# A change to a kernel

A Trainium2 kernel in Tile. Each change is traced through the code before it is run; then its result is given, and at the end why.

## The inputs

The reference program's inputs, by name, type and shape:

~~~text
L0_attn_x: float32 [2, 2048, 256]
L0_attn_Wq: float32 [256, 256]
L0_attn_Wk: float32 [256, 256]
L0_attn_Wv: float32 [256, 512]
L0_attn_Wg: float32 [256, 512]
L0_attn_Wgk1: float32 [256, 16]
L0_attn_Wgk2: float32 [16, 256]
L0_attn_bgk2: float32 [256]
L0_attn_Wo: float32 [512, 256]
L0_attn_g_norm_weight: float32 [128]
L0_ffn_Wr: float32 [256, 8]
L0_ffn_W1: float32 [8, 256, 384]
L0_ffn_W2: float32 [8, 384, 256]
L0_ffn_W3: float32 [8, 256, 384]
L1_attn_ln_gamma: float32 [256]
L1_attn_ln_beta: float32 [256]
L1_attn_W_in: float32 [256, 1024]
L1_attn_conv_w: float32 [512, 1, 4]
L1_attn_conv_b: float32 [512]
L1_attn_A_log: float32 [16]
L1_attn_B_mat: float32 [16, 512]
L1_attn_C_mat: float32 [512, 16]
L1_attn_D_vec: float32 [512]
L1_attn_Wd: float32 [512, 512]
L1_attn_bd: float32 [512]
L1_attn_W_out: float32 [512, 256]
L1_ffn_Wq: float32 [2048, 256]
L1_ffn_keys: float32 [8, 128, 2, 128]
L1_ffn_W_in: float32 [512, 256]
L1_ffn_W_out: float32 [256, 512]
L1_ffn_in_a: float32 [4096, 256]
L1_ffn_in_b: float32 [4096, 512]
L1_ffn_out_a: float32 [4096, 512]
L1_ffn_out_b: float32 [4096, 256]
L2_attn_W_ret: float32 [256, 256]
L2_attn_b_ret: float32 [256]
L2_attn_ln1_scale: float32 [256]
L2_attn_ln1_bias: float32 [256]
L2_attn_W1: float32 [256, 1024]
L2_attn_b1: float32 [1024]
L2_attn_W2: float32 [1024, 256]
L2_attn_b2: float32 [256]
L2_attn_ln2_scale: float32 [256]
L2_attn_ln2_bias: float32 [256]
L2_ffn_k0: bool [512, 1024]
L2_ffn_k1: bool [1024, 1024]
L2_ffn_k2: bool [1024, 256]
L2_ffn_s0: float32 []
L2_ffn_s1: float32 []
L2_ffn_s2: float32 []
L3_attn_q_proj_weight: float32 [256, 256]
L3_attn_k_proj_weight: float32 [256, 256]
L3_attn_v_proj_weight: float32 [256, 256]
L3_attn_o_proj_weight: float32 [256, 256]
L3_ffn_theta: float32 [256, 256]
L3_ffn_phi: float32 [256, 256]
L3_ffn_theta_noise: float32 [256, 256]
L3_ffn_phi_noise: float32 [256, 256]
~~~

## The kernel

This version passes the check below. Parts that the changes do not touch are left out, as marked.

~~~python
from contextlib import ExitStack
import concourse.bass as bass
import concourse.tile as tile
from concourse import mybir
from concourse._compat import with_exitstack
F32 = mybir.dt.float32
U32 = mybir.dt.uint32
U8 = mybir.dt.uint8
BF16 = mybir.dt.bfloat16
AF = mybir.ActivationFunctionType
ALU = mybir.AluOpType
AX = mybir.AxisListType
P = 128
B, S, D = 2, 2048, 256
T = B * S
NT = T // P
EPS = 1e-5
LEVELS = (64, 32, 16, 8, 4, 2, 1)
NEG = -1e30
TINY = 2.0 ** -116
SLOT = 2048
PP = {}
# ... lines 23 to 27 left out
NPP = _at
ROW = {}
# ... lines 30 to 34 left out
NROW = _at
CST = {"ident": 0, "maskq": 128, "maskk": 256, "sel": 384, "one16": 512, "iota8": 513}
NCST = 521
class Ctx:
    pass
def mm(nc, out, pairs):
    n = len(pairs)
    for i, (lhsT, rhs) in enumerate(pairs):
        nc.tensor.matmul(out, lhsT, rhs, start=(i == 0), stop=(i == n - 1))
def norm(g, pool, src, dst, nt):
    nc = g.nc
    st = pool.tile([P, nt, 6], F32, name="ln_st", tag="ln_st")
    mv = pool.tile([P, nt, 2], F32, name="ln_mv", tag="ln_mv")
# ... lines 48 to 50 left out
    rs = pool.tile([P, nt], F32, name="ln_rs", tag="ln_rs")
    nc.scalar.activation(rs, mv[:, :, 1], AF.Sqrt, bias=g.eps)
    nc.vector.reciprocal(rs, rs)
    for i in range(nt):
        nc.vector.tensor_scalar(dst[:, i, :], src[:, i, :], mv[:, i, 0:1], rs[:, i : i + 1],
                                ALU.subtract, ALU.mult)
def turn(g, src, dst, nt, scale=None, bias=None):
    nc = g.nc
    for c in range(2):
        ps = g.psum()
        for i in range(nt):
            nc.tensor.transpose(ps[:, i * P : (i + 1) * P], src[:, i, c * P : (c + 1) * P], g.ident)
        if scale is not None:
            nc.vector.tensor_scalar(dst[:, c, :], ps[:, : nt * P], scale[:, c : c + 1],
                                    bias[:, c : c + 1], ALU.mult, ALU.add)
# ... lines 66 to 69 left out
def wload(g, name, cols, src):
    t = g.w.tile([P, SLOT], F32, name=name, tag="w")
    g.nc.sync.dma_start(t[:, :cols], src)
    return t
def layer0_attn(g, tc, a):
    nc = g.nc
    TB = 256
    nch = TB // P
    with ExitStack() as es:
        wp = es.enter_context(tc.tile_pool(name="gla1", bufs=1))
        wk = es.enter_context(tc.tile_pool(name="gla2", bufs=2))
# ... lines 81 to 84 left out
        gk1 = wp.tile([P, 2, 16], F32, name="gk1")
        nc.sync.dma_start(gk1, a["l0_gk1"])
        gk2 = wp.tile([17, 256], F32, name="gk2")
        nc.sync.dma_start(gk2, a["l0_gk2"])
        lm = wp.tile([P, 7 * 64 + P], U8, name="lm")
        nc.sync.dma_start(lm, a["cst8"])
        cm = wp.tile([P, 2 * TB], F32, name="cm")
# ... lines 92 to 95 left out
        for i in range(2):
            t = wp.tile([P, 2, 2 * nch, P], F32, name=f"AT{i}")
            nc.gpsimd.memset(t, 0.0)
            ATs.append(t)
        for b in range(B):
            St = wk.tile([P, 2, P], F32, name="St", tag="St", bufs=4)
            nc.vector.memset(St, 0.0)
            for blk in range(S // TB):
                tok = b * S + blk * TB
                ti = tok // P
                AT = ATs[blk % 2]
# ... lines 107 to 109 left out
                qT = wk.tile([P, 2, TB], F32, name="qT", tag="qT")
                kT = wk.tile([P, 2, TB], F32, name="kT", tag="kT")
# ... lines 112 to 120 left out
                v = wp.tile([P, nch, 512], F32, name="v", tag="v", bufs=1)
                sg = wp.tile([P, nch, 512], F32, name="sg", tag="sg", bufs=1)
# ... lines 123 to 133 left out
                z1 = wk.tile([17, TB], F32, name="z1", tag="z1")
# ... lines 135 to 139 left out
                la = wk.tile([P, 2 * TB], F32, name="la", tag="la", bufs=1)
                nc.scalar.activation(la, pz, AF.Abs)
                nc.scalar.activation(la, la, AF.Exp, scale=-1.0)
                lr = wk.tile([P, 2 * TB], F32, name="lr", tag="E")
# ... lines 144 to 148 left out
                G = wk.tile([P, 2 * TB], F32, name="G", tag="G")
                nc.vector.tensor_tensor_scan(G, cm, la, 0.0, ALU.mult, ALU.add)
                eG = wk.tile([P, 2, TB], F32, name="eG", tag="eG")
                nc.scalar.activation(eG.rearrange("p c n -> p (c n)"), G, AF.Exp, scale=1.0 / 16)
                qh = wk.tile([P, 2, TB], F32, name="qh", tag="qh")
                nc.vector.tensor_tensor(qh, qT, eG, ALU.mult)
                kh = wk.tile([P, 2, TB], F32, name="kh", tag="kh", bufs=1)
# ... lines 156 to 165 left out
                ks = wk.tile([P, 2, nch, P], F32, name="ks", tag="ks", bufs=1)
# ... lines 167 to 177 left out
                for i in range(nch):
                    Sn = wk.tile([P, 2, P], F32, name="St", tag="St", bufs=4)
# ... lines 180 to 186 left out
                for li, m in enumerate(LEVELS):
# ... lines 188 to 190 left out
                    E = wk.tile([P, 2 * TB], F32, name="E", tag="E")
# ... lines 192 to 195 left out
                    qt = wk.tile([P, TB], F32, name="qt", tag="qt")
# ... lines 197 to 224 left out
                o = wk.tile([P, nch, 4, P], F32, name="o", tag="o", bufs=1)
                for i in range(nch):
                    for r in range(2):
                        ps = g.psum()
                        for c in range(2):
                            h = 2 * c + r
                            nc.tensor.matmul(ps[:, c * P : (c + 1) * P], AT[:, r, c * nch + i, :],
                                             v[:, i, h * P : (h + 1) * P], start=True, stop=False)
                            nc.tensor.matmul(ps[:, c * P : (c + 1) * P],
                                             qh[r * 64 : (r + 1) * 64, c, i * P : (i + 1) * P],
                                             states[i][r * 64 : (r + 1) * 64, c, :], start=False, stop=True)
                        nc.scalar.copy(o[:, i].rearrange("p (c r) d -> p c r d", r=2)[:, :, r, :],
                                       ps[:, : 2 * P].rearrange("p (c d) -> p c d", c=2))
                o3 = o.rearrange("p i h d -> p (i h) d")
                sq = wk.tile([P, 4 * nch, P], F32, name="sq", tag="sq", bufs=1)
                nc.gpsimd.tensor_tensor(sq, o3, o3, ALU.mult)
                rr = wk.tile([P, 4 * nch], F32, name="rr", tag="rr")
# ... lines 242 to 247 left out
                for i in range(nch):
# ... lines 249 to 251 left out
                    oT = wk.tile([P, 4, P], F32, name="oT", tag="oT")
# ... lines 253 to 256 left out
def first_norm(g, pool, ti):
    xn = pool.tile([P, 4, D], F32, name="xn0", tag="xn0", bufs=1)
    norm(g, pool, g.x[:, ti : ti + 4, :], xn, 4)
    turn(g, xn, g.xT[:, :, ti * P : (ti + 4) * P], 4)
def layer0_moe(g, tc, a):
    nc = g.nc
    TB = 512
    NB = T // TB
    with ExitStack() as es:
        wp = es.enter_context(tc.tile_pool(name="moe1", bufs=1))
        wk = es.enter_context(tc.tile_pool(name="moe2", bufs=2))
        wr = wp.tile([P, 2, 8], F32, name="wr")
        nc.sync.dma_start(wr, a["l0_wr"])
        top = wp.tile([P, NT, 8], F32, name="top")
        idx = wp.tile([P, NT, 8], U32, name="idx")
# ... lines 272 to 279 left out
        e = wp.tile([P, NT], F32, name="e")
        nc.vector.tensor_tensor(e, top[:, :, 1], top[:, :, 0], ALU.subtract)
        nc.scalar.activation(e, e, AF.Exp)
        w1 = wp.tile([P, NT], F32, name="w1")
        nc.vector.tensor_scalar(w1, e, 1.0, None, ALU.add)
        nc.vector.reciprocal(w1, w1)
        nc.vector.tensor_tensor(e, e, w1, ALU.mult)
        fi = wp.tile([P, NT, 2], F32, name="fi")
        nc.vector.tensor_copy(fi, idx[:, :, 0:2])
        iota = g.cst[:, CST["iota8"] : CST["iota8"] + 8].unsqueeze(1).to_broadcast([P, NT, 8])
        comb = wp.tile([P, NT, 8], F32, name="comb")
        c2 = wp.tile([P, NT, 8], F32, name="c2")
# ... lines 292 to 295 left out
        for ex in range(8):
            w13 = wload(g, f"w13_{ex}", 1536, a["l0_w13"][ex])[:, :1536].rearrange("p (k n) -> p k n", k=2)
            w2 = wload(g, f"w2_{ex}", 768, a["l0_w2"][ex])[:, :768].rearrange("p (k n) -> p k n", k=3)
            for n in range(NB):
                xt = g.xT[:, :, n * TB : (n + 1) * TB]
                act = wk.tile([P, 3, TB], F32, name="act", tag="act")
# ... lines 302 to 319 left out
def layer1(g, tc, a):
    nc = g.nc
    TB = 256
    nt = TB // P
    with ExitStack() as es:
        wp = es.enter_context(tc.tile_pool(name="l1a", bufs=1))
        wk = es.enter_context(tc.tile_pool(name="l1b", bufs=1))
        bt = wp.tile([P, 4, 16], F32, name="bt")
        nc.sync.dma_start(bt, a["l1_bt"])
        ct = wp.tile([16, 512], F32, name="ct")
        nc.sync.dma_start(ct, a["l1_ct"])
        na = wp.tile([16, 1], F32, name="na")
        nc.sync.dma_start(na, a["l1_alog"])
        nc.scalar.activation(na, na, AF.Exp)
        nc.vector.tensor_scalar(na, na, -1.0, None, ALU.mult)
        inv = wp.tile([P, 16], F32, name="inv")
        nc.vector.memset(inv, 1.0 / 512)
# ... lines 337 to 345 left out
        def pcol(name, i=0):
            return pp[:, PP[name] + i : PP[name] + i + 1]
        for b in range(B):
            prev_xr = prev_hs = None
            for blk in range(S // TB):
                tok = b * S + blk * TB
# ... lines 352 to 354 left out
                xn = wk.tile([P, nt, D], F32, name="xn1", tag="xn1", bufs=2)
                norm(g, wk, xb, xn, nt)
                turn(g, xn, xt, nt)
                hn = wk.tile([P, nt, D], F32, name="hn", tag="hn")
                norm(g, wk, xn, hn, nt)
                hT = wk.tile([P, 2, TB], F32, name="hT", tag="hT")
                turn(g, hn, hT, nt, pp[:, PP["gamma"] : PP["gamma"] + 2], pp[:, PP["beta"] : PP["beta"] + 2])
                xr = wk.tile([P, 4, TB + 3], F32, name="xr", tag="xr", bufs=2)
                if prev_xr is None:
                    nc.gpsimd.memset(xr[:, :, 0:3], 0.0)
                else:
                    nc.gpsimd.tensor_copy(xr[:, :, 0:3], prev_xr[:, :, TB : TB + 3])
                prev_xr = xr
                sgt = wk.tile([P, 4, TB], F32, name="sgt", tag="sgt")
# ... lines 369 to 379 left out
                xs = wk.tile([P, 4, TB], F32, name="xs", tag="xs")
# ... lines 381 to 388 left out
                sp = wk.tile([P, 4, TB], F32, name="sp", tag="sp")
                la = wk.tile([P, 4, TB], F32, name="la1", tag="la1")
# ... lines 391 to 402 left out
                lb = wk.tile([P, 4, TB], F32, name="lb", tag="lb")
# ... lines 404 to 411 left out
                dl = wk.tile([16, TB], F32, name="dl", tag="dl")
                nc.scalar.copy(dl, pd[0:16, 0:TB])
                dA = wk.tile([16, TB], F32, name="dA", tag="dA")
                nc.scalar.activation(dA, pd[0:16, 0:TB], AF.Exp, scale=na)
                nc.vector.tensor_tensor(dl, dl, pb[0:16, 0:TB], ALU.mult)
                hs = wk.tile([16, TB], F32, name="hs", tag="hs", bufs=2)
                nc.vector.tensor_tensor_scan(hs, dA, dl, 0.0 if prev_hs is None else prev_hs[:, TB - 1 : TB],
                                             ALU.mult, ALU.add)
                prev_hs = hs
# ... lines 421 to 436 left out
def layer1_ffn(g, a, wk, xn, xt, xb, wq, keys, fwi, fwo, nt, TB):
    nc = g.nc
    mx = wk.tile([P, 16, nt, 8], F32, name="mx", tag="mx")
    ix = wk.tile([P, 16, nt, 8], U32, name="ix", tag="ix")
    for m2 in range(8):
# ... lines 442 to 446 left out
        qm = wk.tile([P, 2, TB], F32, name="qm", tag="qm", bufs=2)
# ... lines 448 to 456 left out
    gate = wk.tile([P, 8, nt], F32, name="gate", tag="gate")
    nc.vector.tensor_tensor(gate, mx[:, 0:8, :, 0], mx[:, 8:16, :, 0], ALU.add)
    nc.vector.tensor_scalar(gate, gate, 0.0, None, ALU.max)
    fx = wk.tile([P, 16, nt], F32, name="fx", tag="fx")
    nc.vector.tensor_copy(fx, ix[:, :, :, 0])
    nc.vector.scalar_tensor_tensor(fx[:, 0:8, :], fx[:, 0:8, :], 128.0, fx[:, 8:16, :], ALU.mult, ALU.add)
    ind = wk.tile([P, 8, nt], U32, name="ind", tag="ind", bufs=2)
    nc.vector.tensor_scalar(ind, fx[:, 0:8, :], 4095.0, None, ALU.min)
    for j in range(nt):
        tt = slice(j * P, (j + 1) * P)
        hid = g.psum()
        mm(nc, hid, [(xt[:, k, tt], fwi[:, k, :]) for k in range(2)])
        hs = wk.tile([P, 512], F32, name="hid", tag="hid", bufs=2)
        lin = wk.tile([P, 8], F32, name="lin", tag="lin", bufs=2)
        scr = wk.tile([P, 512], F32, name="scr", tag="scr")
        for h in range(8):
            G = wk.tile([P, 768], F32, name="G1", tag="G1", bufs=5)
            nc.gpsimd.indirect_dma_start(G, None, a["tab_in"], bass.IndirectOffsetOnAxis(ap=ind[:, h, j : j + 1], axis=0))
            nc.vector.tensor_tensor_reduce(scr[:, 0:D], xn[:, j, :], G[:, 0:D], gate[:, h, j : j + 1], 0.0,
                                           ALU.mult, ALU.add, lin[:, h : h + 1])
# ... lines 477 to 482 left out
        hT = wk.tile([P, 4, P], F32, name="hgT", tag="hgT")
# ... lines 484 to 487 left out
        lout = wk.tile([P, 8], F32, name="lout", tag="lout", bufs=2)
        for h in range(8):
            G = wk.tile([P, 768], F32, name="G1", tag="G1", bufs=5)
            nc.gpsimd.indirect_dma_start(G, None, a["tab_out"], bass.IndirectOffsetOnAxis(ap=ind[:, h, j : j + 1], axis=0))
            nc.vector.tensor_tensor_reduce(scr, hs, G[:, 0:512], gate[:, h, j : j + 1], 0.0,
                                           ALU.mult, ALU.add, lout[:, h : h + 1])
            nc.vector.scalar_tensor_tensor(xb[:, j, :], G[:, 512:768], lout[:, h : h + 1], xb[:, j, :],
                                           ALU.mult, ALU.add)
def layer2_attn(g, tc, a):
    nc = g.nc
    TB = 512
    nt = 4
    def row(name):
        return g.rows[:, ROW[name] : ROW[name] + D].unsqueeze(1).to_broadcast([P, nt, D])
    def pcol(name, i):
        return g.pp[:, PP[name] + i : PP[name] + i + 1]
    with ExitStack() as es:
        wk = es.enter_context(tc.tile_pool(name="l2a", bufs=1))
        wr = wload(g, "l2_wr", 512, a["l2_wr"])[:, :512].rearrange("p (k n) -> p k n", k=2)
        w1 = wload(g, "l2_w1", 2048, a["l2_w1"]).rearrange("p (k n) -> p k n", k=2)
        w2 = wload(g, "l2_w2", 2048, a["l2_w2"]).rearrange("p (k n) -> p k n", k=8)
        half = wk.tile([P, TB], F32, name="half")
        nc.vector.memset(half, 0.5)
        for b in range(B):
            prev = None
            for blk in range(S // TB):
                tok = b * S + blk * TB
                ti = tok // P
                xb = g.x[:, ti : ti + nt, :]
                xt = g.xT[:, :, tok : tok + TB]
                xn = wk.tile([P, nt, D], F32, name="xn2", tag="xn2")
                norm(g, wk, xb, xn, nt)
                turn(g, xn, xt, nt)
                ret = wk.tile([P, 2, TB], F32, name="ret", tag="ret", bufs=2)
                for c in range(2):
                    ps = g.psum()
                    mm(nc, ps, [(wr[:, k, c * P : (c + 1) * P], xt[:, k, :]) for k in range(2)])
                    sig = wk.tile([P, TB], F32, name="sig", tag="sig")
                    nc.scalar.activation(sig, ps, AF.Sigmoid, bias=pcol("b_ret", c))
                    nc.vector.tensor_tensor_scan(ret[:, c, :], sig, half,
                                                 0.0 if prev is None else prev[:, c, TB - 1 : TB],
                                                 ALU.add, ALU.mult)
                prev = ret
                for i2 in range(2):
                    ps = g.psum()
                    for i in range(2):
                        for c in range(2):
                            ii = 2 * i2 + i
                            nc.tensor.transpose(ps[:, i * D + c * P : i * D + (c + 1) * P],
                                                ret[:, c, ii * P : (ii + 1) * P], g.ident)
                    xv = xn[:, 2 * i2 : 2 * i2 + 2, :].rearrange("p i d -> p (i d)")
                    nc.vector.tensor_tensor(xv, xv, ps, ALU.add)
                h = wk.tile([P, nt, D], F32, name="h2", tag="h2")
                norm(g, wk, xn, h, nt)
                nc.gpsimd.tensor_tensor(h, h, row("ln1s"), ALU.mult)
                nc.gpsimd.tensor_tensor(h, h, row("ln1b"), ALU.add)
                hT = wk.tile([P, 2, TB], F32, name="hT2", tag="hT2")
                turn(g, h, hT, nt)
                f = wk.tile([P, 8, TB], F32, name="f2", tag="f2")
                for m in range(8):
                    ps = g.psum()
                    mm(nc, ps, [(w1[:, k, m * P : (m + 1) * P], hT[:, k, :]) for k in range(2)])
                    nc.scalar.activation(f[:, m, :], ps, AF.Gelu_apprx_tanh, bias=pcol("b1", m))
                nc.gpsimd.tensor_tensor(h, h, row("b2"), ALU.add)
                for i2 in range(2):
                    ps = g.psum()
                    for i in range(2):
                        ii = 2 * i2 + i
                        mm(nc, ps[:, i * D : (i + 1) * D],
                           [(f[:, m, ii * P : (ii + 1) * P], w2[:, m, :]) for m in range(8)])
                    hv = h[:, 2 * i2 : 2 * i2 + 2, :].rearrange("p i d -> p (i d)")
                    nc.vector.tensor_tensor(hv, hv, ps, ALU.add)
                norm(g, wk, h, xn, nt)
                nc.gpsimd.tensor_tensor(xn, xn, row("ln2s"), ALU.mult)
                nc.gpsimd.tensor_tensor(xb, xb, row("ln2b"), ALU.add)
                nc.gpsimd.tensor_tensor(xb, xb, xn, ALU.add)
def layer2_ffn(g, tc, a):
    nc = g.nc
    TB = 512
    with ExitStack() as es:
        wk = es.enter_context(tc.tile_pool(name="l2b", bufs=1))
        w0 = g.w.tile([P, SLOT], F32, name="l2_k0w", tag="w")
        kb = wk.tile([P, 2, 2048], U8, name="kb", tag="kb", bufs=2)
        nc.sync.dma_start(kb, a["l2_k0"])
        nc.vector.tensor_tensor(w0, kb[:, 0, :], kb[:, 1, :], ALU.subtract)
        nc.vector.tensor_scalar(w0, w0, 2.0, None, ALU.mult)
        w0 = w0.rearrange("p (k n) -> p k n", k=2)
        wsl = []
        for q in range(5):
            t = g.w.tile([P, SLOT], F32, name=f"l2_k{q}w", tag="w")
            kc = wk.tile([P, 2, 2048], U8, name="kb", tag="kb", bufs=2)
            nc.sync.dma_start(kc[:, 0, :], a["l2_k12"][q])
            nc.vector.tensor_scalar(t, kc[:, 0, :], 2.0, -1.0, ALU.mult, ALU.add)
            wsl.append(t)
        w1 = [wsl[k // 2][:, (k % 2) * 1024 : (k % 2 + 1) * 1024] for k in range(8)]
        w2 = wsl[4].rearrange("p (k n) -> p k n", k=8)
        s0 = ROW["s"]
        s2x = wk.tile([P, 2], F32, name="s2x")
        nc.vector.tensor_scalar(s2x, g.rows[:, s0 : s0 + 2], 2.0, None, ALU.mult)
        for n in range(T // TB):
            xt = g.xT[:, :, n * TB : (n + 1) * TB]
            h1 = wk.tile([P, 8, TB], F32, name="h1", tag="h1")
            for m in range(8):
                ps = g.psum()
                mm(nc, ps, [(w0[:, k, m * P : (m + 1) * P], xt[:, k, :]) for k in range(2)])
                if m % 2:
                    nc.vector.tensor_scalar(h1[:, m, :], ps, s2x[:, 0:1], 0.0, ALU.mult, ALU.max)
                else:
                    nc.scalar.activation(h1[:, m, :], ps, AF.Relu, scale=s2x[:, 0:1])
            h2 = wk.tile([P, 8, TB], F32, name="h2b", tag="h2b")
            for m in range(8):
                ps = g.psum()
                mm(nc, ps, [(w1[k][:, m * P : (m + 1) * P], h1[:, k, :]) for k in range(8)])
                if m % 2:
                    nc.vector.tensor_scalar(h2[:, m, :], ps, s2x[:, 1:2], 0.0, ALU.mult, ALU.max)
                else:
                    nc.scalar.activation(h2[:, m, :], ps, AF.Relu, scale=s2x[:, 1:2])
            for i2 in range(2):
                ps = g.psum()
                for i in range(2):
                    ii = 2 * i2 + i
                    mm(nc, ps[:, i * D : (i + 1) * D],
                       [(h2[:, m, ii * P : (ii + 1) * P], w2[:, m, :]) for m in range(8)])
                t0 = 4 * n + 2 * i2
                xv = g.x[:, t0 : t0 + 2, :].rearrange("p i d -> p (i d)")
                nc.vector.scalar_tensor_tensor(xv, ps, g.rows[:, s0 + 2 : s0 + 3], xv, ALU.mult, ALU.add)
def polar_weights(g, pool, a, cs):
    nc = g.nc
    th = pool.tile([P, 4, 512], F32, name="th")
    nc.sync.dma_start(th, a["l3_th"])
    an = pool.tile([P, 2, 512], F32, name="an")
    n = pool.tile([P, 2, 512], F32, name="an_n")
    nc.vector.tensor_tensor(an[:, 0, :], th[:, 0, :], th[:, 1, :], ALU.add)
    nc.vector.tensor_tensor(an[:, 1, :], th[:, 2, :], th[:, 3, :], ALU.add)
    nc.vector.tensor_scalar(n[:, 0, :], an[:, 0, :], 0.15915494309189535, 0.25, ALU.mult, ALU.add)
    nc.vector.tensor_scalar(n[:, 1, :], an[:, 1, :], 0.15915494309189535, None, ALU.mult)
    nc.vector.tensor_scalar(n, n, 12582912.0, None, ALU.add)
    nc.vector.tensor_scalar(n, n, 12582912.0, None, ALU.subtract)
    for c in (6.28125, 0.0019350051879882812, 3.019916050561733e-07):
        nc.vector.scalar_tensor_tensor(an, n, -c, an, ALU.mult, ALU.add)
    nc.vector.tensor_scalar(an[:, 0, :], an[:, 0, :], 1.5707963267948966, None, ALU.add)
    nc.vector.tensor_scalar(an, an, 3.1415925, -3.1415925, ALU.min, ALU.max)
    for w in range(2):
        nc.scalar.activation(cs[:, :, w * D : (w + 1) * D], an[:, w, :].rearrange("p (k n) -> p k n", k=2), AF.Sin)
def layer3_ffn(g, tc, a):
    nc = g.nc
    with ExitStack() as es:
        wk = es.enter_context(tc.tile_pool(name="l3f", bufs=2))
        cs = wk.tile([P, 2, 512], F32, name="cs", bufs=1)
        with tc.tile_pool(name="l3p", bufs=1) as pw:
            polar_weights(g, pw, a, cs)
        for n in range(NT // 4):
            xb = g.x[:, 4 * n : 4 * n + 4, :]
            xn = wk.tile([P, 4, D], F32, name="xn3", tag="xn3")
            norm(g, wk, xb, xn, 4)
            turn(g, xn, g.xT[:, :, n * 512 : (n + 1) * 512], 4)
            r = wk.tile([P, 4, D], F32, name="r3", tag="r3")
            for i in range(4):
                t = 4 * n + i
                ps = g.psum()
                mm(nc, ps, [(g.xT[:, k, t * P : (t + 1) * P], cs[:, k, :]) for k in range(2)])
                sq = wk.tile([P, 2, D], F32, name="sq3", tag="sq3")
                nc.scalar.activation(sq.rearrange("p w d -> p (w d)"), ps, AF.Square)
                nc.vector.scalar_tensor_tensor(r[:, i, :], sq[:, 0, :], TINY, sq[:, 1, :], ALU.max, ALU.add)
            nc.scalar.activation(r, r, AF.Sqrt)
            nc.gpsimd.tensor_tensor(xb, xb, r, ALU.add)
def layer3_attn(g, tc, a, out):
    nc = g.nc
    NQ = S // P
    with ExitStack() as es:
        wk = es.enter_context(tc.tile_pool(name="l3a", bufs=2))
        pst = es.enter_context(tc.tile_pool(name="l3s", bufs=3, space=bass.MemoryType.PSUM))
        psa = es.enter_context(tc.tile_pool(name="l3v", bufs=2, space=bass.MemoryType.PSUM))
        wqk = g.w3a.rearrange("p (k n) -> p k n", k=2)
        wv = g.w3b[:, 0:1024].rearrange("p (k n) -> p k n", k=2)
        wo = g.w3b[:, 1024:2048].rearrange("p (h n) -> p h n", h=4)
        sel = g.cst[:, CST["sel"] : CST["sel"] + P]
        one16 = g.cst[:, CST["one16"] : CST["one16"] + 1]
        idb = wk.tile([P, P], BF16, name="idb", bufs=1)
        nc.vector.tensor_copy(idb, g.ident)
        mkb = wk.tile([P, P], BF16, name="mkb", bufs=1)
        nc.vector.tensor_copy(mkb, g.cst[:, CST["maskq"] : CST["maskq"] + P])
        vvs, mns = [], []
        for i in range(2):
            vv = wk.tile([P, NQ, P], F32, name=f"vv3_{i}", bufs=1)
            nc.gpsimd.memset(vv, 0.0)
            nc.gpsimd.memset(vv.rearrange("p t (j e) -> p t j e", e=32)[:, :, :, 16:17], 1.0)
            vvs.append(vv)
            mn = wk.tile([P, 4, P], F32, name=f"mn{i}", bufs=1)
            nc.gpsimd.memset(mn, 0.0)
            mns.append(mn)
        def s_tile():
            return pst.tile([P, 2, 512], F32, name="ps_s", tag="s")
        def v_tile():
            return psa.tile([P, 512], F32, name="ps_v", tag="v")
        def row(j):
            return slice(32 * j, 32 * j + 32)
        class Group:
            pass
        def project(n8):
            G = Group()
            G.b, G.hg = n8 // 4, n8 % 4
            G.qT = wk.tile([P, S], F32, name="qT3", tag="qT3")
            G.kT = wk.tile([P, S], F32, name="kT3", tag="kT3")
            G.vv = vvs[n8 % 2]
            pieces = []
            def qk(n, w, k, st):
                def go():
                    dst = G.kT if w else G.qT
                    if k == 0:
                        st["ps"] = v_tile()
                    c = w * 512 + G.hg * P
                    nc.tensor.matmul(st["ps"], wqk[:, k, c : c + P],
                                     g.xT[:, k, G.b * S + n * 512 : G.b * S + (n + 1) * 512],
                                     start=(k == 0), stop=(k == 1))
                    if k == 1:
                        nc.scalar.activation(dst[:, n * 512 : (n + 1) * 512], st["ps"], AF.Identity,
                                             bias=one16 if w else 0.0)
                return go
            def val(n, i, st):
                def go():
                    if i == 0:
                        st["ps"] = v_tile()
                    t0 = G.b * S + (4 * n + i) * P
                    mm(nc, st["ps"][:, i * P : (i + 1) * P],
                       [(g.xT[:, k, t0 : t0 + P], wv[:, k, G.hg * P : (G.hg + 1) * P]) for k in range(2)])
                    if i == 3:
                        nc.scalar.copy(
                            G.vv[:, 4 * n : 4 * n + 4, :].rearrange("p t (j e) -> p (t j) e", e=32)[:, :, 0:16],
                            st["ps"].rearrange("p (u e) -> p u e", e=32)[:, :, 0:16])
                return go
            for n in range(4):
                for w in range(2):
                    st = {}
                    pieces += [qk(n, w, 0, st), qk(n, w, 1, st)]
            for n in range(4):
                st = {}
                pieces += [val(n, i, st) for i in range(4)]
            return G, pieces
        def greatest(G, fill):
            mp = wk.tile([P, NQ, 4, 4], F32, name="mp", tag="mp")
            nc.gpsimd.memset(mp, -NEG)
            late = []
            for qi in range(NQ):
                nk = (qi + 1) * P
                for ch in range((nk + 511) // 512):
                    k0 = ch * 512
                    w = min(512, nk - k0)
                    last = k0 + w == nk
                    two = [s_tile(), s_tile()]
                    for j in range(4):
                        nc.tensor.matmul(two[j // 2][:, j % 2, 0:w], G.qT[row(j), qi * P : (qi + 1) * P],
                                         G.kT[row(j), k0 : k0 + w], start=True, stop=not last)
                    if last:
                        for j in range(4):
                            nc.tensor.matmul(two[j // 2][:, j % 2, w - P : w], idb, mkb, start=False, stop=True)
                    for jp in range(2):
                        nc.vector.tensor_reduce(mp[:, qi, 2 * jp : 2 * jp + 2, ch], two[jp][:, :, 0:w],
                                                AX.X, ALU.max, negate=True)
                    if late:
                        late.pop(0)()
                    if fill:
                        fill.pop(0)()
                if qi % 4 == 3:
                    late += fold(G, mp, qi // 4)
            for f in late + fill:
                f()
            fill.clear()
        def fold(G, mp, n):
            mn = mns[n % 2]
            st = {}
            def one():
                nc.vector.tensor_reduce(mn.rearrange("p t (j e) -> p t j e", e=32)[:, :, :, 16],
                                        mp[:, 4 * n : 4 * n + 4], AX.X, ALU.min)
            def two():
                st["ps"] = v_tile()
                for i in range(4):
                    nc.tensor.transpose(st["ps"][:, i * P : (i + 1) * P], mn[:, i, :], g.ident)
            def three():
                qv = G.qT[:, n * 512 : (n + 1) * 512]
                nc.vector.tensor_tensor(qv, qv, st["ps"], ALU.add)
            return [one, two, three]
        def weigh(G, av, pts, kt, c0, first, last):
            for j in range(4):
                nc.tensor.matmul(av[row(j), c0:512], G.vv[:, kt, row(j)], pts[j // 2][:, j % 2, c0:512],
                                 start=first, stop=last)
        def divide(G, qb, av, out_pieces, direct):
            sv = wk.tile([P, 512], F32, name="sv", tag="sv", bufs=5)
            nc.vector.tensor_copy(sv, av)
            st = {}
            def sums():
                st["ps"] = v_tile()
                mm(nc, st["ps"], [(sel, sv)])
                rv = wk.tile([P, 512], F32, name="rv", tag="rv")
                nc.vector.reciprocal(rv, st["ps"])
                nc.vector.tensor_tensor(sv, sv, rv, ALU.mult)
            t0 = G.b * NQ + 4 * qb
            def prod(i2):
                def go():
                    ps = v_tile()
                    for i in range(2):
                        ii = 2 * i2 + i
                        mm(nc, ps[:, i * D : (i + 1) * D], [(sv[:, ii * P : (ii + 1) * P], wo[:, G.hg, :])])
                    xv = g.x[:, t0 + 2 * i2 : t0 + 2 * i2 + 2, :].rearrange("p i d -> p (i d)")
                    if direct:
                        nc.vector.tensor_tensor(xv, xv, ps, ALU.add)
                    else:
                        yo = wk.tile([P, 512], F32, name="yo", tag="yo")
                        nc.scalar.copy(yo, ps)
                        nc.gpsimd.tensor_tensor(xv, xv, yo, ALU.add)
                    if G.hg == 3 and i2 == 1:
                        nc.sync.dma_start(out[:, t0 : t0 + 4, :], g.x[:, t0 : t0 + 4, :])
                return go
            out_pieces += [prod(0), prod(1)]
            return sums
        def exponentials(G, direct):
            outs = []
            units = [(qb, kt, n == 0, n == 4 * qb + 3)
                     for qb in range(4)
                     for n, kt in enumerate(list(range(4 * qb, 4 * qb + 4)) + list(range(4 * qb)))]
            held, late, av = None, [], None
            for qb, kt, first, last in units:
                c0 = max(0, kt - 4 * qb) * P
                two = [s_tile(), s_tile()]
                for j in range(4):
                    nc.tensor.matmul(two[j // 2][:, j % 2, c0:512], G.kT[row(j), kt * P : (kt + 1) * P],
                                     G.qT[row(j), qb * 512 + c0 : (qb + 1) * 512], start=True, stop=True)
                pts = []
                for jp in range(2):
                    pt = wk.tile([P, 2, 512], F32, name="pt", tag="pt", bufs=6)
                    nc.scalar.activation(pt[:, :, c0:512], two[jp][:, :, c0:512], AF.Exp, scale=0.25)
                    if kt >= 4 * qb:
                        nc.gpsimd.affine_select(pt[:, :, c0 : c0 + P], pt[:, :, c0 : c0 + P],
                                                pattern=[[0, 2], [1, P]], compare_op=ALU.is_ge, fill=0.0,
                                                base=0, channel_multiplier=-1)
                    pts.append(pt)
                if held:
                    held()
                if late:
                    late.pop(0)()
                def held(qb=qb, pts=pts, kt=kt, c0=c0, first=first, last=last):
                    nonlocal av
                    if first:
                        av = v_tile()
                    weigh(G, av, pts, kt, c0, first, last)
                    if last:
                        late.append(divide(G, qb, av, outs, direct))
                if first and direct and qb:
                    late += outs
                    outs.clear()
            held()
            return late, outs
        with tc.manual_schedule():
            G, pieces = project(0)
            for f in pieces:
                f()
            fill = []
            for n8 in range(8):
                nxt = None
                if n8 < 7:
                    nxt, pieces = project(n8 + 1)
                    fill = fill + pieces
                greatest(G, fill)
                late, outs = exponentials(G, n8 == 7)
                fill = late + outs
                G = nxt
            for f in fill:
                f()
@with_exitstack
def four_layers(ctx: ExitStack, tc: tile.TileContext, a, out):
    nc = tc.nc
    g = Ctx()
    g.nc = nc
    keep = ctx.enter_context(tc.tile_pool(name="keep", bufs=1))
    g.cst = keep.tile([P, NCST], F32, name="cst")
    nc.sync.dma_start(g.cst, a["cst"])
    g.ident = g.cst[:, 0:P]
    g.x = keep.tile([P, NT, D], F32, name="x")
    g.xT = keep.tile([P, 2, T], F32, name="xT")
    xin = a["x"].rearrange("b (n p) d -> p (b n) d", p=P)
    for n in range(8):
        nc.scalar.dma_start(g.x[:, 4 * n : 4 * n + 4, :], xin[:, 4 * n : 4 * n + 4, :])
    g.rows = keep.tile([P, NROW], F32, name="rows")
    nc.scalar.dma_start(g.rows, a["rows"].to_broadcast([P, NROW]))
    g.pp = keep.tile([P, NPP], F32, name="pp")
    nc.scalar.dma_start(g.pp, a["pp"])
    g.eps = keep.tile([P, 1], F32, name="eps")
    nc.vector.memset(g.eps, EPS)
    g.one = keep.tile([P, 1], F32, name="one")
    nc.vector.memset(g.one, 1.0)
    with tc.tile_pool(name="pm", bufs=8, space=bass.MemoryType.PSUM) as pm:
        g.psum = lambda: pm.tile([P, 512], F32, name="ps_m", tag="m")
        with tc.tile_pool(name="w", bufs=7) as g.w:
            layer0_attn(g, tc, a)
            layer0_moe(g, tc, a)
            layer1(g, tc, a)
            layer2_attn(g, tc, a)
            layer2_ffn(g, tc, a)
        w3 = ctx.enter_context(tc.tile_pool(name="w3", bufs=1))
        g.w3a = w3.tile([P, 2048], F32, name="w3a")
        nc.sync.dma_start(g.w3a, a["l3_wqk"])
        g.w3b = w3.tile([P, 2048], F32, name="w3b")
        nc.sync.dma_start(g.w3b, a["l3_wvo"])
        layer3_ffn(g, tc, a)
    layer3_attn(g, tc, a, out.rearrange("b (n p) d -> p (b n) d", p=P))
def _layout(v):
    import numpy as np
    def km(w):
        k, n = w.shape
        return np.ascontiguousarray(w.reshape(k // P, P, n).transpose(1, 0, 2).reshape(P, -1))
    def cat(*ws):
        return np.concatenate(ws, axis=1)
    def pc(x):
        return x.reshape(-1, P).T
    def heads(w):
        o = np.zeros((w.shape[0], 16, 32), w.dtype)
        o[:, :, :16] = w.reshape(w.shape[0], 16, 16)
        return o.reshape(w.shape[0], 512)
    f = np.float32
    i = np.arange(P)
    cst = np.zeros((P, NCST), f)
    cst[:, 0:128] = np.eye(P, dtype=f)
    cst[:, 128:256] = np.where(i[None, :] > i[:, None], f(NEG), f(0))
    cst[:, 256:384] = np.where(i[:, None] > i[None, :], f(NEG), f(0))
    cst[:, 384:512] = i[:, None] == 32 * (i[None, :] // 32) + 16
    cst[:, 512] = i % 32 == 16
    cst[:, 513:521] = np.arange(8)
    cst8 = np.zeros((P, 7 * 64 + P), bool)
    for n, m in enumerate(LEVELS):
        c = np.arange(64)
        cst8[:, n * 64 : (n + 1) * 64] = (i[:, None] // (2 * m) == c[None, :] // m) & (i[:, None] % (2 * m) < m)
    cst8[:, 7 * 64 :] = np.eye(P, dtype=bool)
    d = {"x": v["L0_attn_x"], "cst": cst, "cst8": cst8}
    d["l0_wA"] = km(cat(v["L0_attn_Wq"], v["L0_attn_Wk"], v["L0_attn_Wv"]))
    d["l0_wB"] = cat(km(v["L0_attn_Wg"]), km(v["L0_attn_Wo"]))
    d["l0_gk1"] = km(v["L0_attn_Wgk1"]).reshape(P, 2, 16)
    d["l0_gk2"] = np.concatenate([v["L0_attn_Wgk2"], v["L0_attn_bgk2"][None]], axis=0)
    d["l0_wr"] = km(v["L0_ffn_Wr"]).reshape(P, 2, 8)
    d["l0_w13"] = np.stack([km(cat(v["L0_ffn_W1"][e], v["L0_ffn_W3"][e])) for e in range(8)])
    d["l0_w2"] = np.stack([km(v["L0_ffn_W2"][e]) for e in range(8)])
    d["l1_wi"] = km(v["L1_attn_W_in"])
    d["l1_wd"] = km(v["L1_attn_Wd"])
    d["l1_wc"] = cat(km(v["L1_attn_W_out"]), km(v["L1_ffn_W_in"].T))
    d["l1_bt"] = km(v["L1_attn_B_mat"].T).reshape(P, 4, 16)
    d["l1_ct"] = v["L1_attn_C_mat"].T
    d["l1_alog"] = v["L1_attn_A_log"].reshape(16, 1)
    wq = v["L1_ffn_Wq"].T
    d["l1_wq"] = np.stack([km(wq[:, :1024]), km(wq[:, 1024:])])
    d["l1_keys"] = v["L1_ffn_keys"].transpose(3, 2, 0, 1).reshape(P, -1)
    d["l1_fwo"] = km(v["L1_ffn_W_out"].T)
    d["tab_in"] = cat(v["L1_ffn_in_a"], v["L1_ffn_in_b"])
    d["tab_out"] = cat(v["L1_ffn_out_a"], v["L1_ffn_out_b"])
    d["l2_wr"] = km(v["L2_attn_W_ret"])
    d["l2_w1"] = km(v["L2_attn_W1"])
    d["l2_w2"] = km(v["L2_attn_W2"])
    k0, k1, k2 = (v[f"L2_ffn_k{n}"] for n in range(3))
    d["l2_k0"] = np.stack([km(k0[:256]), km(k0[256:])], axis=1)
    d["l2_k12"] = np.stack([km(k1[256 * q : 256 * (q + 1)]) for q in range(4)] + [km(k2)])
    d["l3_wqk"] = km(cat(heads(v["L3_attn_q_proj_weight"].T), heads(v["L3_attn_k_proj_weight"].T)))
    d["l3_wvo"] = cat(km(heads(v["L3_attn_v_proj_weight"].T)), km(heads(v["L3_attn_o_proj_weight"]).T))
    d["l3_th"] = np.stack([km(v["L3_ffn_" + n]) for n in ("theta", "theta_noise", "phi", "phi_noise")], axis=1)
    d["pp"] = cat(pc(v["L1_attn_ln_gamma"]), pc(v["L1_attn_ln_beta"]),
                  v["L1_attn_conv_w"].reshape(4, P, 4).transpose(1, 0, 2).reshape(P, 16),
                  pc(v["L1_attn_conv_b"]), pc(v["L1_attn_D_vec"]), pc(v["L1_attn_bd"]),
                  pc(v["L2_attn_b_ret"]), pc(v["L2_attn_b1"]))
    d["rows"] = np.concatenate(
        [v["L0_attn_g_norm_weight"], v["L2_attn_ln1_scale"], v["L2_attn_ln1_bias"], v["L2_attn_b2"],
         v["L2_attn_ln2_scale"], v["L2_attn_ln2_bias"]]
        + [np.reshape(v[f"L2_ffn_s{n}"], (1,)) for n in range(3)])[None]
    return {n: np.ascontiguousarray(x) for n, x in d.items()}
def _build(arrays):
    import concourse.bacc as bacc
    nc = bacc.Bacc("TRN2", target_bir_lowering=False, num_devices=1)
    a = {n: nc.dram_tensor(f"in_{n}", x.shape, mybir.dt.from_np(x.dtype), kind="ExternalInput").ap()
         for n, x in arrays.items()}
    out = nc.dram_tensor("out_0", (B, S, D), F32, kind="ExternalOutput").ap()
    with tile.TileContext(nc) as tc:
        four_layers(tc, a, out)
    return nc
def kernel(**inputs):
    import numpy as np
    from concourse.bass_utils import run_bass_kernel_spmd
    arrays = _layout({n: np.asarray(x) for n, x in inputs.items()})
    nc = _build(arrays)
    r = run_bass_kernel_spmd(nc, [{f"in_{n}": x for n, x in arrays.items()}], core_ids=[0])
    return r.results[0]["out_0"]
~~~

## The check

Each version is built for the chip and then run in the instruction-level simulator with its race detector on. The run must end, and the outputs must be finite and agree with the reference within bounds. A version can fail by a data race, a semaphore race, a deadlock, NaN or inf, wrong values, a read of memory that it has not written, or a refusal by the build. The simulator fills memory that was never written with NaN and refuses most reads of bytes that still belong to an earlier tile. Tile gives a tile its slot at its first write; tiles of one tag take their slots in the order in which the code first writes them, while other ready work may be reordered; a deadlock over slots is found when the kernel is built.

## Change 1, to the kernel above

~~~diff
--- before.py
+++ after.py
@@ -703,6 +703,7 @@
                     if k == 1:
                         nc.scalar.activation(dst[:, n * 512 : (n + 1) * 512], st["ps"], AF.Identity,
                                              bias=one16 if w else 0.0)
+                go.goes_on = k == 1
                 return go
             def val(n, i, st):
                 def go():
@@ -715,6 +716,7 @@
                         nc.scalar.copy(
                             G.vv[:, 4 * n : 4 * n + 4, :].rearrange("p t (j e) -> p (t j) e", e=32)[:, :, 0:16],
                             st["ps"].rearrange("p (u e) -> p u e", e=32)[:, :, 0:16])
+                go.goes_on = i > 0
                 return go
             for n in range(4):
                 for w in range(2):
@@ -750,9 +752,9 @@
                         fill.pop(0)()
                 if qi % 4 == 3:
                     late += fold(G, mp, qi // 4)
-            for f in late + fill:
-                f()
-            fill.clear()
+            while fill and getattr(fill[0], "goes_on", False):
+                fill.pop(0)()
+            return late + fill
         def fold(G, mp, n):
             mn = mns[n % 2]
             st = {}
@@ -800,12 +802,12 @@
                 return go
             out_pieces += [prod(0), prod(1)]
             return sums
-        def exponentials(G, direct):
+        def exponentials(G, late, direct):
             outs = []
             units = [(qb, kt, n == 0, n == 4 * qb + 3)
                      for qb in range(4)
                      for n, kt in enumerate(list(range(4 * qb, 4 * qb + 4)) + list(range(4 * qb)))]
-            held, late, av = None, [], None
+            held = av = None
             for qb, kt, first, last in units:
                 c0 = max(0, kt - 4 * qb) * P
                 two = [s_tile(), s_tile()]
@@ -847,8 +849,8 @@
                 if n8 < 7:
                     nxt, pieces = project(n8 + 1)
                     fill = fill + pieces
-                greatest(G, fill)
-                late, outs = exponentials(G, n8 == 7)
+                late = greatest(G, fill)
+                late, outs = exponentials(G, late, n8 == 7)
                 fill = late + outs
                 G = nxt
             for f in fill:
~~~

### Trace

1. The diff, hunk by hunk.
- Hunk 1: `go.goes_on = k == 1` marks a `qk` closure. No tile is touched.
- Hunk 2: `go.goes_on = i > 0` marks a `val` closure. No tile is touched.
- Hunk 3: `greatest` no longer runs `late + fill` and clears `fill`. It runs leading pieces marked `goes_on`, then returns `late + fill`. This moves pieces that touch `mp`, `mns`, `G.qT` and PSUM tag "v" (2 slots).
- Hunk 4: `exponentials` takes `late` as a parameter, and `held = av = None` replaces the triple.
- Hunk 5: the caller passes the returned list on.

2. Python scoping. `held` uses `nonlocal av`, and `av` is still bound in `exponentials` by `held = av = None`. `late` is a parameter, so `late.append(...)` inside `held` closes over it and `late += outs` rebinds a local. `getattr(fill[0], "goes_on", False)` covers `sums`, `prod` and fold closures, which carry no attribute. Each attribute is set in the body of `qk` or `val` before `return go`. The names all resolve.

3. How many pieces can be left when `greatest` ends? Chunk trips are (qi+1)*128/512 rounded up: 4 trips for qi 0-3, 8 for qi 4-7, 12 for qi 8-11, 16 for qi 12-15, so 40 in all. `project` gives 8*2 = 16 `qk` pieces plus 4*4 = 16 `val` pieces, 32 in all.
- n8=0: `fill` has 32. All are popped by trip 32.
- n8=1: `fill` is `late + outs` from the exponentials plus 32. That prefix is counted in step 4.

4. What does `exponentials` return? There are 4+8+12+16 = 40 units. `late` starts as fold(3)'s `[one, two, three]`, popped at units 0, 1 and 2. `held` of unit 3 (last of qb 0) runs in unit 4, appends `sums` and it is popped at once. The same happens at units 12 and 24. The final `held()` appends the fourth `sums`, which stays. With `direct` false, `outs` holds 8 `prod` pieces. The return is 1 + 8 = 9, so `fill` at n8=1..6 is 9 + 32 = 41.

5. So 40 trips leave one piece at n8=1..6: the last, `val(3, 3, st)`. Its `goes_on` is `3 > 0`, true, so the `while` pops and runs it before the return. Could the next group's `vv` miss its tail? No: that piece does the final matmul pair and the `nc.scalar.copy` into `G.vv[:, 12:16]`, before group n8+1 is read. At n8=7 only 9 pieces exist and all go. The returned list is therefore exactly fold(3)'s three closures in every group.

6. Could an earlier fold be pending as well? fold(2) is appended after qi=11; qi=12 alone has 4 trips and pops all three. fold(0) and fold(1) are likewise followed by 8 and 12 trips. Only fold(3) crosses the boundary.

7. Does any unit read `G.qT` block 3 before `three` adds the negated maximum? `three` writes `G.qT[:, 1536:2048]` at unit 2. Units read `G.qT[row(j), qb * 512 + c0 : (qb + 1) * 512]`: units 0-3 read 0..511, units 4-11 read 512..1023, units 12-23 read 1024..1535, and unit 24 is the first to read 1536 and up. Blocks 0, 1 and 2 were folded inside `greatest`. The write comes 22 units before its first reader in program order, and Tile adds the read-after-write wait. The score matmuls of `greatest` that read the unfolded block 3 all precede unit 0, so the in-place add waits for them, not the reverse.

8. Is `mp` intact when `one` runs late? `one` reads `mp[:, 12:16]`, and its last chunk reductions were emitted at qi=15. Chunks never computed hold `-NEG` = 1e30 from the memset; for qi 12-15 all four chunks exist. The next `mp` is allocated in the next `greatest`, on another slot of a pool with bufs=2, and `one` is already emitted. `mns[1]` is read by `two` at unit 1 and next rewritten by fold(1) of the following group. Both are later in order.

9. PSUM tag "v", two slots, under the new interleaving. Unit 0: `held` is None and `one` takes no tile. Unit 1: `held` of unit 0 takes `av`, first written by `weigh`; then `two` takes the second slot for four transposes. Would a third tile be wanted while both live? Unit 2: `held` only accumulates into `av`, then `three` reads `st["ps"]`, the last use of the second slot. Unit 3: nothing is pending. Unit 4: `divide` copies `av` to `sv`, then `sums` takes a tile; the slot from `two` is already free after `three`. Unit 5 takes the new `av`, with the slot of the old `av` released by the copy. At most two live tiles exist at any point.

10. Did an open `val` tile cross into the exponentials, which would make three with `av` and `two`? Step 5 shows that the only leftover closes its tile before the return. An open `qk` tile would need at least 17 leftover pieces, and there is one at most.

11. In-order wait cycle across engines: `two` on TensorE at unit 1 waits for `one` on VectorE, issued at unit 0. `one` needs the reductions of `greatest`, whose matmuls precede it on TensorE. `three` on VectorE waits for the transposes before it. The "s" tiles (3 slots) of unit 2 need the activations of unit 0 and unit 1, which depend on earlier score matmuls. Every wait points backwards in program order, so none closes a cycle.

12. Last group, `direct` true. Unit 4: `sums` is appended and popped, then `late += outs` adds two `prod` pieces, popped at units 5 and 6 beside the live `av`, each opening and closing one tile. Would fold(3) delay `sums` past a `prod`? It is gone by unit 2, and the list is first in, first out anyway. After the end, `fill` is `[sums, prod, prod]`, run by the closing loop; `prod(1)` still issues the output DMA for qb 3.

13. `sv` slots, bufs=5: four live from one group. Their `prod` pieces are the first nine in the next `fill`, drained by trip 9, before new `sv` tiles. `qT3`/`kT3`, bufs=2: `project(n8+1)` writes slots last read in `exponentials` of group n8-1, before the current `greatest`.

14. Operands and the PSUM rule: the transposes, the VectorE add with one PSUM input and the reduction are unchanged instructions. The Trainium skill's PSUM page says that two engines must not share a bank and quadrant at once. `av` and the fold tile are separate one-bank tiles, and live tiles never share a bank. The transposes accumulate nothing, and the open `av` group keeps its own `has_written` bits.

15. Weighing: no fault was met. The riskiest new access is fold(3)'s `three`, which rewrites `G.qT` block 3 inside the exponentials; `late.pop(0)()` at unit 2 closes it against the first read at unit 24. The second is the lone leftover `val`, closed by the `while` on `goes_on`. The forecast is that this version builds, ends and agrees with the reference.

Verdict before the run: it passes the check (chance of passing: 95 in 100).

### Result

The version passed the check. It also gave the right result on a Trainium2 chip.

## Why change 1 passed

A near version deadlocked:

~~~text
DeadlockException: Deadlock detected!
Tile ps_v_21842 (needed by I-21843, InstMatmult from kernel.py::763) is waiting for a slot of tag 'v' of pool 'l3v' (bufs=2); all of that tag's slots are held by ps_v_21785, ps_v_21837.
If the tiles on a line above must be live at the same time, raise bufs= for their tag or give some of them another tag.
  line 969, in kernel: nc = _build(arrays)
  line 962, in _build: with tile.TileContext(nc) as tc:
~~~

From that version to this one:

~~~diff
--- before.py
+++ after.py
@@ -704,4 +704,5 @@
                         nc.scalar.activation(dst[:, n * 512 : (n + 1) * 512], st["ps"], AF.Identity,
                                              bias=one16 if w else 0.0)
+                go.goes_on = k == 1
                 return go
             def val(n, i, st):
@@ -716,4 +717,5 @@
                             G.vv[:, 4 * n : 4 * n + 4, :].rearrange("p t (j e) -> p (t j) e", e=32)[:, :, 0:16],
                             st["ps"].rearrange("p (u e) -> p u e", e=32)[:, :, 0:16])
+                go.goes_on = i > 0
                 return go
             for n in range(4):
@@ -751,4 +753,6 @@
                 if qi % 4 == 3:
                     late += fold(G, mp, qi // 4)
+            while fill and getattr(fill[0], "goes_on", False):
+                fill.pop(0)()
             return late + fill
         def fold(G, mp, n):
~~~

PSUM tag "v" of `psa` has `bufs=2`, and that is where this change could most easily have broken. Filled groups with `n8` 1 to 6 start `greatest` with 9 + 32 = 41 pieces and pop one in each of 40 trips. The leftover is `val(3, 3, st)`, the piece that ends the use of a tile opened by `val(3, 0, st)`. In this version `go.goes_on = i > 0` marks it, and `while fill and getattr(fill[0], "goes_on", False):` runs it before `exponentials`.

The near version lacks these lines. There the list handed on is `[one, two, three, val(3, 3)]`. At unit 1 `held` opens `av` beside the unfinished value tile, then `two` wants a third slot. The piece that would release the value tile stands behind `two`. Counting from the near diff's header, line 763 is `nc.tensor.transpose(...)` in `two`, so the waiting tile is `two`'s. The two holders are likely the value tile (`ps_v_21785`) and `av` (`ps_v_21837`); the message does not name their roles.

The rule comes from the message: a tile waits while all slots of its tag are held. In the kernel before the change, `for f in late + fill:` finished everything before the group's first `av` was opened.

The trace in hindsight. Steps 5, 9 and 10 decided it together: one leftover out of 41 pieces against 40 trips, that leftover closed by the `while`, and so at most two live "v" tiles when `two` runs at unit 1. The recount confirms 40 trips, 40 units, a return of 9 pieces, 9 at `n8` = 7, and 22 units between `three` and its first reader. One detail of step 13 is false: the first nine pieces of the next `fill` are one `sums` and eight `prod` pieces, as step 4 counts, not nine `prod` pieces; its conclusion about the `sv` slots stands. The near version's deadlock bears out step 10's question about three tiles. The build settles slots for the late fold and the simulator pass settles values; the chip result is stated separately and agrees. No step rested on left-out lines.

To carry over. When queued closures that share one tile are carried from one loop into another that opens tiles of the same tag, count the pieces against the trips and check that no tile is left open at the boundary, since under `tc.manual_schedule()` a request for a further slot deadlocks when all slots of the tag are held and their releases are queued behind it.
